# Merging the two layer-norm reciprocal-square-root chains on GpSimd into one call per step, and moving the embedding gather and the next sequences' statistics and normalisation to other points of the step

A Trainium2 kernel in raw Bass, reviewed for correctness before it was run.

## The reference

~~~python
import numpy as np
import jax
import jax.numpy as jnp
def _softmax(x, axis=-1):
    return jax.nn.softmax(x, axis=axis)
def _gelu(x):
    return jax.nn.gelu(x, approximate=True)
def _silu(x):
    return jax.nn.silu(x)
def _sigmoid(x):
    return jax.nn.sigmoid(x)
def _layernorm(x, axis=-1, eps=1e-05):
    m = jnp.mean(x, axis=axis, keepdims=True)
    v = jnp.var(x, axis=axis, keepdims=True)
    return (x - m) / jnp.sqrt(v + eps)
def _scatter_add(tgt, idx, src, axis=0):
    return tgt.at[idx].add(src)
def _segment_sum(src, seg, n):
    return jax.ops.segment_sum(src, seg, n)
kernel_name = 'mk_lm_tower_d1_tok_ids1024_r4_e734ad'
def setup_inputs(seed: int=0):
    np.random.seed(seed)
    _w = jnp.asarray
    def _rec_inputs():
        import jax
        import jax.numpy as jnp
        _rk = jax.random.key(seed)
        x = jax.random.randint(jax.random.fold_in(_rk, 1), (64, 256), 0, 12564, jnp.int32)
        return x
    x = _rec_inputs()
    def _L0_tok_setup():
        import jax, jax.numpy as jnp
        import numpy as np
        VOCAB = 50257
        EMBED = 256
        key = jax.random.key(seed)
        k1, k2 = jax.random.split(key)
        x = jax.random.randint(k1, (4, 1024), 0, VOCAB, dtype=jnp.int32)
        emb = jax.random.truncated_normal(k2, -3.0, 3.0, (VOCAB, EMBED), dtype=jnp.float32)
        return {'x': x, 'embeddings': emb}
    _L0_tok_all = _L0_tok_setup()
    _L0_tok_in = {k: v for k, v in _L0_tok_all.items() if k in ('embeddings',)}
    del _L0_tok_all
    def _L0_attn_setup():
        import jax, jax.numpy as jnp
        import numpy as np
        HIDDEN = 256
        HEADS = 16
        HEAD_DIM = HIDDEN // HEADS
        B, S = (4, 512)
        key = jax.random.key(seed)
        ks = jax.random.split(key, 10)
        scale = 1.0 / np.sqrt(HIDDEN)
        def lin(k):
            return jax.random.uniform(k, (HIDDEN, HIDDEN), jnp.float32, -scale, scale)
        return {'x': jax.random.normal(ks[0], (B, S, HIDDEN), jnp.float32), 'Wq': lin(ks[1]), 'bq': jnp.zeros((HIDDEN,), jnp.float32), 'Wk': lin(ks[2]), 'bk': jnp.zeros((HIDDEN,), jnp.float32), 'Wv': lin(ks[3]), 'bv': jnp.zeros((HIDDEN,), jnp.float32), 'Wo': lin(ks[4]), 'bo': jnp.zeros((HIDDEN,), jnp.float32), 'head_mask': jnp.ones((HEADS,), jnp.float32)}
    _L0_attn_all = _L0_attn_setup()
    _L0_attn_in = {k: v for k, v in _L0_attn_all.items() if k in ('Wq', 'bq', 'Wk', 'bk', 'Wv', 'bv', 'Wo', 'bo', 'head_mask')}
    del _L0_attn_all
    def _L0_ffn_setup():
        import jax, jax.numpy as jnp
        import numpy as np
        D_MODEL = 256
        EXPERT_DIM = 128
        N_EXPERTS = 8
        TOP_K = 2
        def _sq_relu(h):
            return jnp.square(jax.nn.relu(h))
        key = jax.random.key(seed)
        ks = jax.random.split(key, 6)
        s = 0.02
        x = jax.random.normal(ks[0], (2, 512, D_MODEL), dtype=jnp.float32)
        Ws1 = jax.random.normal(ks[1], (D_MODEL, EXPERT_DIM), dtype=jnp.float32) * s
        Ws2 = jax.random.normal(ks[2], (EXPERT_DIM, D_MODEL), dtype=jnp.float32) * s
        W1 = jax.random.normal(ks[3], (N_EXPERTS, D_MODEL, EXPERT_DIM), dtype=jnp.float32) * s
        W2 = jax.random.normal(ks[4], (N_EXPERTS, EXPERT_DIM, D_MODEL), dtype=jnp.float32) * s
        Wr = jax.random.normal(ks[5], (D_MODEL, N_EXPERTS), dtype=jnp.float32) * s
        return {'x': x, 'Ws1': Ws1, 'Ws2': Ws2, 'W1': W1, 'W2': W2, 'Wr': Wr}
    _L0_ffn_all = _L0_ffn_setup()
    _L0_ffn_in = {k: v for k, v in _L0_ffn_all.items() if k in ('Ws1', 'Ws2', 'W1', 'W2', 'Wr')}
    del _L0_ffn_all
    return {'x': x, 'L0_tok_embeddings': _L0_tok_in['embeddings'], 'L0_attn_Wq': _L0_attn_in['Wq'], 'L0_attn_bq': _L0_attn_in['bq'], 'L0_attn_Wk': _L0_attn_in['Wk'], 'L0_attn_bk': _L0_attn_in['bk'], 'L0_attn_Wv': _L0_attn_in['Wv'], 'L0_attn_bv': _L0_attn_in['bv'], 'L0_attn_Wo': _L0_attn_in['Wo'], 'L0_attn_bo': _L0_attn_in['bo'], 'L0_attn_head_mask': _L0_attn_in['head_mask'], 'L0_ffn_Ws1': _L0_ffn_in['Ws1'], 'L0_ffn_Ws2': _L0_ffn_in['Ws2'], 'L0_ffn_W1': _L0_ffn_in['W1'], 'L0_ffn_W2': _L0_ffn_in['W2'], 'L0_ffn_Wr': _L0_ffn_in['Wr']}
def reference(x, L0_tok_embeddings, L0_attn_Wq, L0_attn_bq, L0_attn_Wk, L0_attn_bk, L0_attn_Wv, L0_attn_bv, L0_attn_Wo, L0_attn_bo, L0_attn_head_mask, L0_ffn_Ws1, L0_ffn_Ws2, L0_ffn_W1, L0_ffn_W2, L0_ffn_Wr):
    import jax
    import jax.numpy as jnp
    def _L0_tok_ref(x, embeddings):
        import jax, jax.numpy as jnp
        import numpy as np
        VOCAB = 50257
        EMBED = 256
        return jnp.take(embeddings, x, axis=0)
    def _L0_attn_ref(x, Wq, bq, Wk, bk, Wv, bv, Wo, bo, head_mask):
        import jax, jax.numpy as jnp
        import numpy as np
        HIDDEN = 256
        HEADS = 16
        HEAD_DIM = HIDDEN // HEADS
        B, S = (4, 512)
        b, s, _ = x.shape
        q = (x @ Wq.T + bq).reshape(b, s, HEADS, HEAD_DIM)
        k = (x @ Wk.T + bk).reshape(b, s, HEADS, HEAD_DIM)
        v = (x @ Wv.T + bv).reshape(b, s, HEADS, HEAD_DIM)
        attn = jnp.einsum('bqhd,bkhd->bhqk', q, k) / np.sqrt(HEAD_DIM).astype(np.float32)
        attn = jax.nn.softmax(attn, axis=-1)
        attn = attn * head_mask[None, :, None, None]
        out = jnp.einsum('bhqk,bkhd->bqhd', attn, v).reshape(b, s, HIDDEN)
        return out @ Wo.T + bo
    def _L0_ffn_ref(x, Ws1, Ws2, W1, W2, Wr):
        import jax, jax.numpy as jnp
        import numpy as np
        D_MODEL = 256
        EXPERT_DIM = 128
        N_EXPERTS = 8
        TOP_K = 2
        def _sq_relu(h):
            return jnp.square(jax.nn.relu(h))
        shape = x.shape
        xf = x.reshape(-1, D_MODEL)
        out_shared = _sq_relu(xf @ Ws1) @ Ws2
        logits = xf @ Wr
        top_vals, top_idx = jax.lax.top_k(logits, TOP_K)
        rw = jax.nn.softmax(top_vals.astype(jnp.float32), axis=-1).astype(x.dtype)
        onehot = jax.nn.one_hot(top_idx, N_EXPERTS, dtype=x.dtype)
        prob = jnp.einsum('tk,tke->te', rw, onehot)
        prob = jnp.trunc(prob)
        h = _sq_relu(jnp.einsum('td,edf->tef', xf, W1))
        y = jnp.einsum('tef,efd->ted', h, W2)
        out_routed = jnp.einsum('ted,te->td', y, prob)
        return (out_shared + out_routed).reshape(shape)
    h = _L0_tok_ref(x, L0_tok_embeddings)
    h = h + _L0_attn_ref(_layernorm(h, axis=-1), L0_attn_Wq, L0_attn_bq, L0_attn_Wk, L0_attn_bk, L0_attn_Wv, L0_attn_bv, L0_attn_Wo, L0_attn_bo, L0_attn_head_mask)
    h = h + _L0_ffn_ref(_layernorm(h, axis=-1), L0_ffn_Ws1, L0_ffn_Ws2, L0_ffn_W1, L0_ffn_W2, L0_ffn_Wr)
    return h
_drawn_inputs = setup_inputs
def setup_inputs(seed=0):
    import zlib
    import numpy as np
    out = dict(_drawn_inputs(seed))
    spreads = {'L0_attn_bq': (0.0, 0.8),
     'L0_attn_bk': (0.0, 0.8),
     'L0_attn_bv': (0.0, 0.1),
     'L0_attn_bo': (0.0, 0.1)}
    factors = {'L0_attn_Wq': 5.558, 'L0_attn_Wk': 5.448}
    for name, (base, spread) in spreads.items():
        noise = np.random.default_rng([zlib.crc32(name.encode()), seed]).standard_normal(out[name].shape)
        drawn = base * np.exp(spread * noise) if base else spread * noise
        out[name] = jnp.asarray(drawn.astype(out[name].dtype))
    for name, factor in factors.items():
        out[name] = (out[name] * factor).astype(out[name].dtype)
    return out
~~~

## The kernel before

This version passed the check below.

Parts that the change does not touch are left out, as marked.

~~~python
import concourse.bass as bass
from concourse import mybir
from contextlib import ExitStack
F32 = mybir.dt.float32
F32R = mybir.dt.float32r
BF16 = mybir.dt.bfloat16
I32 = mybir.dt.int32
ALU = mybir.AluOpType
ACT = mybir.ActivationFunctionType
AX = mybir.AxisListType
P = 128
TERMS = [(0, 0), (0, 1), (0, 2), (1, 0), (1, 1), (2, 0)]
PIECES = (3, 2, 1)
EPS = 1e-5
def wait(eng, sem, value):
    if not isinstance(value, int) or value > 0:
        eng.wait_ge(sem, value)
def waits_apart(eng, held, *waits):
    if all(isinstance(value, int) for _, value in waits):
        for sem, value in waits:
            wait(eng, sem, value)
    else:
        waits = [(sem, eng.to_reg(value)) for sem, value in waits]
        eng.wait_ge(*held)
        for sem, value in waits:
            eng.wait_ge(sem, value)
def tower(nc, ids, emb, wq, bq, wk, bk, wv, bv, wo, bo, mask, ws1, ws2, w1, w2, wr, out):
    SEQS, TOK, D = out.shape
    HEADS = 16
    HD = D // HEADS
    CH = TOK // P
    DC = D // P
    HC = P // HD
    GH = 4
    F = ws1.shape[1]
    EXPERTS = wr.shape[1]
    ROWS = len(TERMS) * HD
    SROWS = ROWS + 2
    W = DC * TOK
    ctx = ExitStack()
    with ctx:
        def sb(name, shape, dt=F32):
            return ctx.enter_context(nc.sbuf_tensor(name, shape, dt))
        def bank(name):
            return ctx.enter_context(nc.psum_tensor(name, [P, W], F32))
        def sem(name):
            return ctx.enter_context(nc.semaphore(name))
        parts_dram = nc.dram_tensor("parts_dram", [2, 3, D, TOK], BF16, kind="Internal").ap()
        max_dram = nc.dram_tensor("max_dram", [2, 2, HEADS // 2 * TOK], BF16, kind="Internal").ap()
        sums_dram = nc.dram_tensor("sums_dram", [2, GH, DC * TOK], F32, kind="Internal").ap()
        inv_dram = nc.dram_tensor("inv_dram", [2 * GH, DC * TOK], F32, kind="Internal").ap()
        o_dram = nc.dram_tensor("o_dram", [2, GH, HD, DC * TOK], F32, kind="Internal").ap()
        z_dram = nc.dram_tensor("z_dram", [SEQS, TOK, D], F32, kind="Internal").ap()
        ident = sb("ident", [P, P])
        ids_sb = sb("ids_sb", [P, SEQS * CH], I32)
        ids_now = sb("ids_now", [P, CH], I32)
        wq_sb, wk_sb, wv_sb, wo_sb, wo_raw = (sb(n, [P, DC, D]) for n in ("wq_sb", "wk_sb", "wv_sb", "wo_sb", "wo_raw"))
        def halves(name, shape):
            return sb(name + "_hi", shape, F32R), sb(name + "_lo", shape, F32R)
        wq_2, wk_2, wv_2, wo_2 = (halves(n, [P, DC, D]) for n in ("wq", "wk", "wv", "wo"))
        bqk = sb("bqk", [P, 2 * DC])
        bv_sb = sb("bv_sb", [P, D])
        bo_sb = sb("bo_sb", [P, D])
        mask_sb = sb("mask_sb", [P, DC])
        ws1_sb = sb("ws1_sb", [P, DC, F])
        ws2_sb = sb("ws2_sb", [P, D])
        wr_sb = sb("wr_sb", [P, 3, DC, P])
        ws1_2, ws2_2, wr_2 = halves("ws1", [P, DC, F]), halves("ws2", [P, D]), halves("wr", [P, 3, DC, P])
        minus_half = sb("minus_half", [P, CH])
        x = sb("x", [P, 3, CH, D])
        stat1, mv1 = sb("stat1", [P, CH, 6]), sb("mv1", [P, CH, 2])
        rs1 = sb("rs1", [P, 5, CH])
        xn = sb("xn", [P, CH, D])
        xT_2 = halves("xT", [P, DC, TOK])
        qk = sb("qk", [P, 2, DC, TOK])
        qk_rest = sb("qk_rest", [P, 2, DC, TOK])
        parts = sb("parts", [P, 2, 3, DC, TOK], BF16)
        stack_q = [sb(f"stack_q{i}", [P, HEADS, TOK], BF16) for i in range(3)]
        stack_k = [sb(f"stack_k{i}", [P, HEADS, TOK], BF16) for i in range(3)]
        stacks = (stack_q, stack_k)
        v = sb("v", [P, 3, CH, HEADS, 2 * HD])
# ... lines 82 to 84 left out
        oT = sb("oT", [P, 2, DC, TOK])
        sums = sb("sums", [P, HEADS * TOK // P])
        inv_sums = sb("inv_sums", [P, HEADS * TOK // P])
        inv_wide = sb("inv_wide", [P, DC, TOK])
        o_packed = sb("o_packed", [P, DC, TOK])
        o_turned = sb("o_turned", [P, DC, TOK])
        o_2 = halves("o", [P, DC, TOK])
        xb = sb("xb", [P, 3, CH, D])
        h1 = sb("h1", [P, CH, D])
        stat2, mv2 = sb("stat2", [P, CH, 6]), sb("mv2", [P, CH, 2])
        rs2 = sb("rs2", [P, 5, CH])
        z = sb("z", [P, CH, D])
        zT_2 = halves("zT", [P, DC, TOK])
        zT = sb("zT", [P, DC, TOK])
        hid_relu = sb("hid_relu", [P, TOK])
        hid = sb("hid", [P, TOK])
        hid_2 = halves("hid", [P, TOK])
        lgT = sb("lgT", [P, TOK])
        top = sb("top", [P, 3, CH, 8])
        weight = sb("weight", [P, CH])
        o_sb = sb("o_sb", [P, CH, D])
        logits = sb("logits", [P, SEQS * CH, EXPERTS])
        gap = sb("gap", [P, SEQS * CH])
        first_w = sb("first_w", [P, 4, SEQS * CH])
        best = sb("best", [P, SEQS * CH])
        prob = sb("prob", [P, SEQS * CH, EXPERTS])
        any_p = sb("any_p", [P, P])
        flag_f = sb("flag_f", [1, 1])
# ... lines 113 to 123 left out
        ones_made, v_ones_made = sem("ones_made"), sem("v_ones_made")
        zeros_made = sem("zeros_made")
        wo_masked = sem("wo_masked")
        qkv_hi, qkv_lo = sem("qkv_hi"), sem("qkv_lo")
        w_hi, w_lo = sem("w_hi"), sem("w_lo")
        ids_picked = sem("ids_picked")
        x_in = sem("x_in")
        xb_done = sem("xb_done")
        ln1_stats = sem("ln1_stats")
        ln1_chain = sem("ln1_chain")
        xn_done = sem("xn_done")
        xT_ready = sem("xT_ready")
        xT_hi, xT_lo = sem("xT_hi_done"), sem("xT_lo_done")
        q_ready, k_ready, v_ready = sem("q_ready"), sem("k_ready"), sem("v_ready")
        qk_done = sem("qk_done")
        part0_done = sem("part0_done")
        rest_done = [sem("q_rest_done"), sem("k_rest_done")]
        part1_done = sem("part1_done")
        part2_done = sem("part2_done")
# ... lines 143 to 152 left out
        oT_done = sem("oT_done")
        sums_out, o_out = sem("sums_out"), sem("o_out")
        sums_in, inv_done = sem("sums_in"), sem("inv_done")
        inv_out, inv_in = sem("inv_out"), sem("inv_in")
        o_in = sem("o_in")
        o_turned_done = sem("o_turned_done")
        o_hi, o_lo = sem("o_hi_done"), sem("o_lo_done")
        h1_ready, h1_done = sem("h1_ready"), sem("h1_done")
        ln2_stats = sem("ln2_stats")
        ln2_chain = sem("ln2_chain")
        z_done = sem("z_done")
        z_out = sem("z_out")
        zT_ready, zT_hi, zT_lo = sem("zT_ready"), sem("zT_hi_done"), sem("zT_lo_done")
        hid_ready, relu_done, hid_done = sem("hid_ready"), sem("relu_done"), sem("hid_done")
        hid_hi, hid_lo = sem("hid_hi_done"), sem("hid_lo_done")
        lg_ready, lg_done = sem("lg_ready"), sem("lg_done")
        lg_turned, lg_kept, gap_done = sem("lg_turned"), sem("lg_kept"), sem("gap_done")
        top_done = sem("top_done")
        y_ready, y_done = sem("y_ready"), sem("y_done")
# ... lines 172 to 178 left out
        STEPS = SEQS + 4
        FIRST = 5
        LAST = FIRST + (SEQS - 2 - FIRST) // 3 * 3
        def stages(t):
            return tuple(0 <= t - lag < SEQS for lag in range(5))
        def steps(eng, step):
            for t in range(FIRST):
                step(t, t % 3, stages(t), True)
            with eng.Fori(FIRST, LAST - 2, 3) as t:
                for i in range(3):
                    step(t + i if i else t, (FIRST + i) % 3, (True,) * 5, False)
            for t in range(LAST, STEPS):
                step(t, t % 3, stages(t), True)
        held = (consts_made, CONSTS)
        def each_sequence(eng, body):
            body(0)
            with eng.Fori(1, SEQS) as s:
                body(s)
        def rest(eng, t, which):
# ... lines 198 to 209 left out
        def _(sp):
# ... lines 211 to 224 left out
            for j in range(3):
                sp.dma_start(wr_sb[:, j, :, 32 * j:32 * j + EXPERTS], wr.rearrange(chunks, p=P)).then_inc(weights_in, 16)
            def step(t, turn, on, edge):
                a, b, c, d, e = on
                if d:
                    s = t - 3
                    waits_apart(sp, held, (oT_done, 2 * s + 2), (sums_in, 16 * s), (o_in, 16 * s))
                    sp.dma_start(sums_dram.rearrange("g i n -> i g n"),
                                 oT[HD::P // GH, :, :, :].rearrange("i g c n -> i g (c n)")).then_inc(sums_out, 16)
# ... lines 234 to 237 left out
                if d:
                    waits_apart(sp, held, (sums_out, 16 * s + 16), (inv_done, s))
                    sp.dma_start(sums[:, :], sums_dram.rearrange("g i (k n) -> (g i k) n", n=HEADS * TOK // P)).then_inc(sums_in, 16)
                if e:
                    wait(sp, z_done, CH * (t - 3))
                    sp.dma_start(z_dram[bass.ds(t - 4, 1), :, :].rearrange("o (c p) n -> p (o c) n", p=P), z[:, :, :]).then_inc(z_out, 16)
                if d:
                    waits_apart(sp, held, (o_out, GH * 16 * s + GH * 16), (o_turned_done, s))
                    sp.dma_start(o_packed[:, :, :].rearrange("p c n -> p (c n)"), o_dram.rearrange("g i r n -> (g i r) n")).then_inc(o_in, 16)
                    waits_apart(sp, held, (inv_done, s + 1), (inv_in, 16 * s))
                    sp.dma_start(inv_dram.rearrange("k (m n) -> (k m) n", n=HEADS * TOK // P), inv_sums[:, :]).then_inc(inv_out, 16)
                def save_parts(which):
                    waits_apart(sp, held, (stacked[which], 16 * len(PIECES) * t), (part2_done, 2 * t + which + 1))
                    sp.dma_start(parts_dram[which].rearrange("k (c p) n -> p k c n", p=P),
                                 parts[:, which, :, :, :]).then_inc(parts_out[which], 16)
                def load_stack(which):
                    waits_apart(sp, held, (parts_out[which], 16 * t + 16), (t_ready, HEADS * (t - 2)))
                    src = parts_dram[which].rearrange("k (d h) n -> d k (h n)", d=HD)
                    dst = stacks[which][turn][:, :, :].rearrange("r h n -> r (h n)")
                    row = 0
                    for part, terms in enumerate(PIECES):
                        rows = src[:, part:part + 1, :].broadcast_to([HD, terms, HEADS * TOK]) if which == 0 else src[:, 0:terms, :]
                        sp.dma_start(dst[row:row + terms * HD, :], rows).then_inc(stacked[which], 16)
                        row += terms * HD
                if a:
# ... lines 263 to 278 left out
            steps(sp, step)
            sp.wait_ge(out_out, 16 * SEQS)
            sp.wait_ge(z_out, 16 * SEQS)
        @block.gpsimd
        def _(pool):
            def constants():
                pool.memset(ident[:, :], 0.0).then_inc(consts_made, 1)
                pool.wait_ge(consts_made, 1)
                pool.affine_select(out=ident[:, :], in_=ident[:, :], compare_op=ALU.not_equal, fill=1.0, base=0,
                                   pattern=[[-1, P]], channel_multiplier=1).then_inc(consts_made, 1)
                pool.memset(minus_half[:, :], -0.5).then_inc(consts_made, 1)
                pool.wait_ge(consts_made, CONSTS)
            def zeros():
# ... lines 292 to 295 left out
                pool.memset(lgT[:, :], 0.0).then_inc(zeros_made, 1)
            def gather(s, turn):
                wait(pool, x_in, 16 * CH * s)
                pool.tensor_copy(ids_now[:, :], ids_sb[:, bass.ds(CH * s, CH)]).then_inc(ids_picked, 1)
                waits_apart(pool, held, (ids_picked, s + 1), (xb_done, s - 2), (xn_done, CH * (s - 2)))
                for c in range(CH):
                    pool.indirect_dma_start(out=x[:, turn, c, :], out_offset=None, in_=emb,
                                            in_offset=bass.IndirectOffsetOnAxis(ap=ids_now[:, c:c + 1], axis=0)
                                            ).then_inc(x_in, 16)
            def rsqrt(s, mv, rs, stats, chain, used):
                waits_apart(pool, held, (stats, 2 * CH * (s + 1)), (used, CH * s))
                ve, y, yy, f, r = (rs[:, i, :] for i in range(5))
                pool.tensor_scalar(ve, mv[:, :, 1], EPS, None, ALU.add).then_inc(chain, 1)
                wait(pool, chain, 6 * s + 1)
                pool.tensor_tensor(y, ve, minus_half[:, :], ALU.pow).then_inc(chain, 1)
                wait(pool, chain, 6 * s + 2)
                pool.tensor_tensor(yy, y, y, ALU.mult).then_inc(chain, 1)
                wait(pool, chain, 6 * s + 3)
                pool.tensor_tensor(f, yy, ve, ALU.mult).then_inc(chain, 1)
                waits_apart(pool, held, (chain, 6 * s + 4))
                pool.tensor_scalar(yy, f, -0.5, 1.5, ALU.mult, ALU.add).then_inc(chain, 1)
                wait(pool, chain, 6 * s + 5)
                pool.tensor_tensor(r, y, yy, ALU.mult).then_inc(chain, 1)
            def third_part(t, which):
                wait(pool, part1_done, 2 * t + which + 1)
                wait(pool, parts_out[which], 16 * t)
                wait(pool, rest_done[which], t + 1)
                pool.tensor_tensor(parts[:, which, 2, :, :], qk_rest[:, which, :, :], parts[:, which, 1, :, :],
                                   ALU.subtract).then_inc(part2_done, 1)
            def step(t, turn, on, edge):
                a, b, c, d, e = on
                if b:
                    s = t - 1
                    if edge and t == 1:
                        pool.wait_ge(weights_in, 16 * WEIGHTS)
                    wait(pool, h1_done, s - 2)
                    wait(pool, x_in, 16 * CH * (s + 1))
                    for ch in range(CH):
                        ins = pool.tensor_tensor(xb[:, (turn - 1) % 3, ch, :], x[:, (turn - 1) % 3, ch, :], bo_sb[:, :], ALU.add)
                    ins.then_inc(xb_done, 1)
                if e:
                    rsqrt(t - 4, mv2, rs2, ln2_stats, ln2_chain, z_done)
                if a:
                    third_part(t, 0)
                    rest(pool, t, 1)
                    third_part(t, 1)
                if e:
                    wait(pool, relu_done, t - 3)
                    wait(pool, hid_lo, t - 4)
                    pool.tensor_tensor(hid[:, :], hid_relu[:, :], hid_relu[:, :], ALU.mult).then_inc(hid_done, 1)
                    wait(pool, hid_hi, t - 3)
                    wait(pool, hid_done, t - 3)
                    wait(pool, y_ready, t - 4)
                    pool.tensor_tensor(hid_2[1][:, :], hid[:, :], hid_2[0][:, :].bitcast(F32), ALU.subtract).then_inc(hid_lo, 1)
                if d:
                    s = t - 3
                    wait(pool, inv_in, 16 * (s + 1))
                    wait(pool, o_in, 16 * (s + 1))
                    wait(pool, o_hi, s)
                    pool.tensor_tensor(o_turned[:, :, :], o_packed[:, :, :], inv_wide[:, :, :], ALU.mult).then_inc(o_turned_done, 1)
                if d:
                    wait(pool, o_hi, t - 2)
                    wait(pool, o_turned_done, t - 2)
                    wait(pool, h1_ready, t - 3)
                    pool.tensor_tensor(o_2[1][:, :, :], o_turned[:, :, :], o_2[0][:, :, :].bitcast(F32), ALU.subtract).then_inc(o_lo, 1)
                if not edge or t + 1 < SEQS:
                    rsqrt(t + 1, mv1, rs1, ln1_stats, ln1_chain, xn_done)
                if not edge or t + 2 < SEQS:
                    gather(t + 2, (turn + 2) % 3)
            constants()
            pool.wait_ge(ids_in, 16)
            gather(0, 0)
            zeros()
            rsqrt(0, mv1, rs1, ln1_stats, ln1_chain, xn_done)
            gather(1, 1)
            steps(pool, step)
        @block.scalar
        def _(act):
            act.wait_ge(qkv_in, 16 * QKV)
            act.wait_ge(consts_made, CONSTS)
            for w, w_2 in ((wq_sb, wq_2), (wk_sb, wk_2), (wv_sb, wv_2)):
                act.activation(w_2[0][:, :, :], w[:, :, :], ACT.Copy).then_inc(qkv_hi, 1)
            def first_max_part(s, half):
                wait(act, max_turned, 2 * s + half + 1)
# ... lines 380 to 390 left out
            def take_qk(s, which, bank):
# ... lines 392 to 395 left out
                for ch in range(DC):
                    for dst, done in ((qk[:, which, ch, :], qk_done), (parts[:, which, 0, ch, :], part0_done)):
                        act.activation(dst, bank[:, ch * TOK:(ch + 1) * TOK], ACT.Identity,
                                       bias=bqk[:, which * DC + ch:which * DC + ch + 1]).then_inc(done, 1)
            def step(t, turn, on, edge):
                a, b, c, d, e = on
                if edge and t == 2:
                    act.wait_ge(wo_masked, DC)
                    act.activation(wo_2[0][:, :, :], wo_sb[:, :, :], ACT.Copy).then_inc(w_hi, 1)
# ... lines 405 to 407 left out
                for h in range(HEADS):
# ... lines 409 to 447 left out
                    if h == 11 and e:
                        wait(act, lg_ready, t - 3)
                        at = 32 * ((turn + 1) % 3)
                        if edge and t == 4:
                            act.wait_ge(zeros_made, ZEROS)
                        if turn == 2:
                            wait(act, lg_turned, t - 2)
                        act.activation(lgT[at:at + 32, :], g_bank[0][at:at + 32, 0:TOK], ACT.Copy).then_inc(lg_done, 1)
                    if h == 3 and c:
                        save_max(t - 2, 1)
# ... lines 458 to 461 left out
            steps(act, step)
            act.wait_ge(gap_done, SEQS + 2)
            act.activation(first_w[:, 0, :], gap[:, :], ACT.Exp).then_inc(route_exp, 1)
            act.wait_ge(flag_done, 1)
# ... lines 466 to 472 left out
                        act.activation(hid_relu[:, :], g_bank[1][:, 0:TOK], ACT.Relu).then_inc(e_relu_done, 1)
                        act.wait_ge(e_relu_done, s * EXPERTS + (e + 1))
                        act.activation(hid[:, :], hid_relu[:, :], ACT.Square).then_inc(e_hid_done, 1)
                each_sequence(act, route_one)
        @block.vector
        def _(dve):
            for i in range(3):
                dve.memset(v[:, i, :, :, HD:2 * HD], 1.0).then_inc(v_ones_made, 1)
            dve.wait_ge(consts_made, CONSTS)
            def statistics(src, s, stat, mv, stats, chain, before=None):
                wait(dve, chain, 6 * s)
                for ch in range(CH):
                    dve.bn_stats(stat[:, ch, :], src[:, ch, :]).then_inc(stats, 1)
                for ch in range(CH):
                    waits_apart(dve, held, (stats, 2 * CH * s + ch + 1))
                    dve.bn_aggr(mv[:, ch, :], stat[:, ch, :]).then_inc(stats, 1)
            def norm(dst, src, s, mv, rs, stats, chain, done):
                wait(dve, chain, 6 * (s + 1))
                wait(dve, stats, 2 * CH * (s + 1))
                for ch in range(CH):
                    dve.tensor_scalar(dst[:, ch, :], src[:, ch, :], mv[:, ch, 0:1], rs[:, 4, ch:ch + 1],
                                      ALU.subtract, ALU.mult).then_inc(done, 1)
            def norm_x_1(s, turn):
                wait(dve, x_in, 16 * CH * (s + 1))
                statistics(x[:, turn, :, :], s, stat1, mv1, ln1_stats, ln1_chain)
            def norm_x_2(s, turn):
                wait(dve, xT_ready, s)
                norm(xn, x[:, turn, :, :], s, mv1, rs1, ln1_stats, ln1_chain, xn_done)
            def second_max_part(s, half):
                wait(dve, max_hi, 2 * s + half + 1)
                dve.tensor_tensor(max_parts[half][:, 1, :], g_bank[1][0:HEADS, 0:P], max_parts[half][:, 0, :],
                                  ALU.subtract).then_inc(max_lo, 1)
            def step(t, turn, on, edge):
                a, b, c, d, e = on
                if edge and t == 0:
                    dve.wait_ge(qkv_in, 16 * QKV)
                    for i in range(3):
                        dve.memset(stack_k[i][ROWS:SROWS, :, :], 1.0).then_inc(ones_made, 1)
                if edge and t == 2:
                    dve.wait_ge(w_hi, 4)
                    for w, (hi, lo) in ((wo_sb[:, :, :], (x[:, :, :] for x in wo_2)), (ws1_sb[:, :, :], (x[:, :, :] for x in ws1_2)),
# ... lines 514 to 516 left out
                        dve.tensor_tensor(lo, w, hi.bitcast(F32), ALU.subtract).then_inc(w_lo, 1)
                if edge and t == 1:
                    dve.wait_ge(zeros_made, ZEROS)
                    dve.wait_ge(weights_in, 16 * WEIGHTS)
                    for ch in range(DC):
                        dve.tensor_scalar(wo_sb[:, ch, :], wo_raw[:, ch, :], mask_sb[:, ch:ch + 1], None, ALU.mult).then_inc(wo_masked, 1)
                for h in range(HEADS):
                    if h == 11 and b:
# ... lines 525 to 530 left out
                    if b:
# ... lines 532 to 534 left out
                        wait(dve, max_turned, 2 * (t - 1) + half - 1)
                        at = (h % 8) * CH
                        dve.tensor_reduce(neg_max[half][:, at:at + CH], s_bank[h % 2][:, :].rearrange("p (c n) -> p c n", c=CH),
                                          AX.X, ALU.max, negate=True).then_inc(max_done, 1)
                    if h == 0 and e:
                        s = t - 4
                        wait(dve, h1_ready, s + 1)
                        wait(dve, xb_done, s + 1)
                        wait(dve, y_done, s)
                        dve.tensor_tensor(h1[:, :, :], g_bank[1][:, :].rearrange("p (c n) -> p c n", c=CH),
                                          xb[:, (turn - 4) % 3, :, :], ALU.add).then_inc(h1_done, 1)
                    if h == 2 and c:
                        second_max_part(t - 2, 1)
                    if h == 1 and e:
                        wait(dve, h1_done, t - 3)
                        statistics(h1[:, :, :], t - 4, stat2, mv2, ln2_stats, ln2_chain)
                    if h == 4 and e:
                        wait(dve, zT_ready, t - 4)
                        wait(dve, z_out, 16 * (t - 4))
                        norm(z, h1[:, :, :], t - 4, mv2, rs2, ln2_stats, ln2_chain, z_done)
                    if h == 7 and e:
                        wait(dve, zT_hi, t - 3)
                        wait(dve, lg_ready, t - 4)
                        dve.tensor_tensor(zT_2[1][:, :, :], g_bank[0][:, :].rearrange("p (c n) -> p c n", c=DC),
                                          zT_2[0][:, :, :].bitcast(F32), ALU.subtract).then_inc(zT_lo, 1)
                    for which in range(2):
                        if h == (5, 7)[which] and a:
                            if which == 0:
                                rest(dve, t, 0)
# ... lines 564 to 571 left out
                    if h == 8 and a:
                        wait(dve, v_ready, t + 1)
                        wait(dve, pv_ready, 4 * (t - 2))
                        for ch in range(CH):
                            ins = dve.tensor_tensor(v[:, turn, ch, :, 0:HD],
                                                    g_bank[1][:, ch * D:(ch + 1) * D].rearrange("p (h e) -> p h e", e=HD),
                                                    bv_sb[:, :].rearrange("p (h e) -> p h e", e=HD), ALU.add)
                        ins.then_inc(v_done, 1)
                    if h == 12 and e and turn == 1:
                        s = t - 4
                        waits_apart(dve, held, (lg_turned, s + 3))
                        have = range(2, 3) if edge and t == 4 else range(3)
                        for j in have:
                            for ch in range(CH):
                                ins = dve.max(top[:, j, ch, :], g_bank[0][:, ch * P + 32 * j:ch * P + 32 * j + EXPERTS])
                        ins.then_inc(top_done, 3)
                        j, n = have[0], len(have)
                        kept = bass.ds(CH * (s + 1 - n), CH * n)
                        dve.tensor_copy(logits[:, kept, :].rearrange("p (j c) e -> p j c e", c=CH),
                                        g_bank[0][:, 0:CH * P].rearrange("p (c j e) -> p j c e", c=CH, j=P // 32)[:, j:3, :, 0:EXPERTS]
                                        ).then_inc(lg_kept, 3)
                        wait(dve, top_done, s + 3)
                        dve.tensor_tensor(gap[:, kept].rearrange("p (j c) -> p j c", c=CH), top[:, j:3, :, 1], top[:, j:3, :, 0],
                                          ALU.subtract).then_inc(gap_done, 3)
                    if h == 9 and (not edge or t + 1 < SEQS):
                        norm_x_1(t + 1, (turn + 1) % 3)
                    if h == 15 and (not edge or t + 1 < SEQS):
                        norm_x_2(t + 1, (turn + 1) % 3)
                    if h == 14 and e:
                        wait(dve, y_ready, t - 3)
                        wait(dve, out_out, 16 * (t - 4))
                        dve.tensor_tensor(o_sb[:, :, :], g_bank[0][:, :].rearrange("p (c n) -> p c n", c=CH), h1[:, :, :],
                                          ALU.add).then_inc(y_done, 1)
            norm_x_1(0, 0)
            for w, w_2 in ((wq_sb, wq_2), (wk_sb, wk_2), (wv_sb, wv_2)):
                dve.wait_ge(qkv_hi, 3)
                dve.tensor_tensor(w_2[1][:, :, :], w[:, :, :], w_2[0][:, :, :].bitcast(F32), ALU.subtract).then_inc(qkv_lo, 1)
            norm_x_2(0, 0)
            steps(dve, step)
            n = [0]
            def link(ins):
                n[0] += 1
                ins.then_inc(route, 1)
                dve.wait_ge(route, n[0])
            dve.wait_ge(route_exp, 1)
            link(dve.tensor_scalar(first_w[:, 1, :], first_w[:, 0, :], 1.0, None, ALU.add))
            link(dve.reciprocal(first_w[:, 2, :], first_w[:, 1, :]))
            link(dve.tensor_scalar(first_w[:, 3, :], first_w[:, 2, :], 1.0, None, ALU.is_ge))
            link(dve.tensor_reduce(any_p[:, 0:1], first_w[:, 3, :], AX.X, ALU.max))
            dve.wait_ge(flag_turned, 1)
# ... lines 622 to 625 left out
            with dve.If(flag > 0):
                link(dve.tensor_reduce(best[:, :], logits[:, :, :], AX.X, ALU.max))
                link(dve.tensor_tensor(prob[:, :, :], logits[:, :, :],
                                       best[:, :].unsqueeze(2).broadcast_to([P, SEQS * CH, EXPERTS]), ALU.is_ge))
                link(dve.tensor_tensor(prob[:, :, :], prob[:, :, :],
                                       first_w[:, 3, :].unsqueeze(2).broadcast_to([P, SEQS * CH, EXPERTS]), ALU.mult))
                def route_one(s):
                    dve.wait_ge(e_o_in, s * 16 + 16)
                    for e in range(EXPERTS):
                        dve.wait_ge(e_y_ready, s * EXPERTS + (e + 1))
                        for ch in range(CH):
# ... lines 637 to 641 left out
                            dve.scalar_tensor_tensor(out=o_sb[:, ch, :], in0=g_bank[0][:, ch * D:(ch + 1) * D],
                                                     scalar=weight[:, ch:ch + 1], in1=o_sb[:, ch, :],
                                                     op0=ALU.mult, op1=ALU.add).then_inc(e_added, 1)
                each_sequence(dve, route_one)
            assert n[0] == ROUTE
        @block.tensor
        def _(pe):
            pe.wait_ge(consts_made, CONSTS)
            pe.wait_ge(qkv_lo, 3)
            def turn_tile(bank, src, last_sem):
                for dc in range(DC):
                    for ch in range(CH):
                        at = dc * TOK + ch * P
                        ins = pe.transpose(bank[:, at:at + P], src[:, ch, dc * P:(dc + 1) * P], ident[:, :])
                ins.then_inc(last_sem, 1)
            def product(out, left, right, chunks):
# ... lines 658 to 666 left out
            def scores(s, h, turn):
                if h == 0:
                    for done in stacked:
                        wait(pe, done, 16 * len(PIECES) * (s + 1))
                wait(pe, max_done, HEADS * s + h - 1)
                for ch in range(CH):
                    ins = pe.matmul(s_bank[h % 2][:, ch * TOK:(ch + 1) * TOK],
                                    stack_q[turn][0:ROWS, h, ch * P:(ch + 1) * P], stack_k[turn][0:ROWS, h, :],
                                    start=True, stop=True)
                ins.then_inc(s_ready, 1)
            def scores_turned(s, h, turn):
# ... lines 678 to 680 left out
                for ch in range(CH):
                    ins = pe.matmul(t_bank[h % 2][:, ch * TOK:(ch + 1) * TOK],
                                    stack_k[turn][0:SROWS, h, ch * P:(ch + 1) * P], stack_q[turn][0:SROWS, h, :],
                                    start=True, stop=True)
                ins.then_inc(t_ready, 1)
            def attend(s, g, turn):
                wait(pe, exp_done, HEADS * s + GH * (g + 1))
                wait(pe, oT_done, 2 * s + g // 2 - 1)
                if g == 0:
                    wait(pe, v_done, s + 1)
                at = (g % 2) * TOK
                for ch in range(CH):
                    for i in range(GH):
                        h = GH * g + i
                        ins = pe.matmul(o_bank[g // 2][32 * i:32 * i + 32, at:at + TOK], v[:, turn, ch, h, :],
                                        probs[:, h % 8, ch, :], start=(ch == 0), stop=(ch == CH - 1),
                                        skip_group_check=True)
                ins.then_inc(pv_ready, 1)
            def turn_max(s, half):
                wait(pe, max_done, HEADS * s + 8 * (half + 1))
                pe.transpose(g_bank[1][:, 0:P], neg_max[half][:, :], ident[:, :]).then_inc(max_turned, 1)
            def step(t, turn, on, edge):
                a, b, c, d, e = on
                b0, b1 = g_bank
                if edge and t == 2:
                    pe.wait_ge(ones_made, 3)
                    pe.wait_ge(v_ones_made, 3)
                if edge and t == 3:
                    pe.wait_ge(w_lo, 4)
                for h in range(HEADS):
                    if b:
                        scores(t - 1, h, (turn - 1) % 3)
                    if h == 0:
                        wait(pe, y_done, t - 4)
                        if edge:
                            wait(pe, part0_done, 2 * DC * min(t, SEQS))
                        if a:
                            wait(pe, xn_done, CH * (t + 1))
                            turn_tile(b0, xn, xT_ready)
                    if c:
                        scores_turned(t - 2, h, (turn - 2) % 3)
                    if h == 1:
# ... lines 723 to 725 left out
                        if edge:
                            wait(pe, max_lo, min(2 * t - 3, 2 * SEQS))
                            wait(pe, v_done, min(t, SEQS))
                        if c:
                            turn_max(t - 2, 1)
# ... lines 731 to 741 left out
                    if h == 5 and e:
                        if a:
                            wait(pe, part0_done, 2 * DC * t + DC)
                        wait(pe, z_done, CH * (t - 3))
                        turn_tile(b0, z, zT_ready)
                    if h in (7, 8) and a:
# ... lines 748 to 790 left out
            steps(pe, step)
            pe.wait_ge(lg_kept, SEQS + 2)
            pe.wait_ge(route, 4)
            pe.transpose(g_bank[0][:, 0:P], any_p[:, :], ident[:, :]).then_inc(flag_turned, 1)
# ... lines 795 to 817 left out
        def _(sp):
            sp.wait_ge(flag_done, 1)
            flag = sp.value_load(flag_i[0:1, 0:1], min_val=0, max_val=1)
            with sp.If(flag > 0):
# ... lines 822 to 831 left out
                each_sequence(sp, route_one)
                sp.wait_ge(e_out, SEQS * 16)
QKV = 6
WEIGHTS = 8
CONSTS = 3
ZEROS = 5
ROUTE = 8
_ORDER = ["ids", "emb", "wq", "bq", "wk", "bk", "wv", "bv", "wo", "bo", "mask", "ws1", "ws2", "w1", "w2", "wr"]
def kernel(x, L0_tok_embeddings, L0_attn_Wq, L0_attn_bq, L0_attn_Wk, L0_attn_bk, L0_attn_Wv, L0_attn_bv,
# ... lines 841 to 864 left out
    for name in _ORDER:
        arrays[f"in_{name}"] = data[name]
        args.append(nc.dram_tensor(f"in_{name}", data[name].shape, mb.dt.from_np(data[name].dtype), kind="ExternalInput").ap())
    out = nc.dram_tensor("out_0", (seqs, tok, d), mb.dt.float32, kind="ExternalOutput").ap()
# ... lines 869 to 872 left out
~~~

## The change

The pipelined tower ran two short GpSimd chains per step, one for the first layer norm's variance and one for the second's. The change puts both sets of statistics side by side in `mv` and `rs`, so one six-instruction chain serves sequence t+1's first norm and sequence t-4's second norm, counted by a single semaphore `ln_chain`. VectorE takes statistics two sequences ahead (`norm_x_1(t + 2)` at h 13) and normalises at h 10. GpSimd issues the gather for t+2 near the start of the step, so the tail of its step no longer holds up the next normalisation.

~~~diff
--- before.py
+++ after.py
@@ -65,12 +65,13 @@
         ws1_sb = sb("ws1_sb", [P, DC, F])
         ws2_sb = sb("ws2_sb", [P, D])
         wr_sb = sb("wr_sb", [P, 3, DC, P])
         ws1_2, ws2_2, wr_2 = halves("ws1", [P, DC, F]), halves("ws2", [P, D]), halves("wr", [P, 3, DC, P])
-        minus_half = sb("minus_half", [P, CH])
+        minus_half = sb("minus_half", [P, 2 * CH])
         x = sb("x", [P, 3, CH, D])
-        stat1, mv1 = sb("stat1", [P, CH, 6]), sb("mv1", [P, CH, 2])
-        rs1 = sb("rs1", [P, 5, CH])
+        stat1 = sb("stat1", [P, CH, 6])
+        mv = sb("mv", [P, 2 * CH, 2])
+        rs = sb("rs", [P, 5, 2 * CH])
         xn = sb("xn", [P, CH, D])
         xT_2 = halves("xT", [P, DC, TOK])
         qk = sb("qk", [P, 2, DC, TOK])
         qk_rest = sb("qk_rest", [P, 2, DC, TOK])
@@ -90,10 +91,9 @@
         o_turned = sb("o_turned", [P, DC, TOK])
         o_2 = halves("o", [P, DC, TOK])
         xb = sb("xb", [P, 3, CH, D])
         h1 = sb("h1", [P, CH, D])
-        stat2, mv2 = sb("stat2", [P, CH, 6]), sb("mv2", [P, CH, 2])
-        rs2 = sb("rs2", [P, 5, CH])
+        stat2 = sb("stat2", [P, CH, 6])
         z = sb("z", [P, CH, D])
         zT_2 = halves("zT", [P, DC, TOK])
         zT = sb("zT", [P, DC, TOK])
         hid_relu = sb("hid_relu", [P, TOK])
@@ -129,9 +129,9 @@
         ids_picked = sem("ids_picked")
         x_in = sem("x_in")
         xb_done = sem("xb_done")
         ln1_stats = sem("ln1_stats")
-        ln1_chain = sem("ln1_chain")
+        ln_chain = sem("ln_chain")
         xn_done = sem("xn_done")
         xT_ready = sem("xT_ready")
         xT_hi, xT_lo = sem("xT_hi_done"), sem("xT_lo_done")
         q_ready, k_ready, v_ready = sem("q_ready"), sem("k_ready"), sem("v_ready")
@@ -158,9 +158,8 @@
         o_turned_done = sem("o_turned_done")
         o_hi, o_lo = sem("o_hi_done"), sem("o_lo_done")
         h1_ready, h1_done = sem("h1_ready"), sem("h1_done")
         ln2_stats = sem("ln2_stats")
-        ln2_chain = sem("ln2_chain")
         z_done = sem("z_done")
         z_out = sem("z_out")
         zT_ready, zT_hi, zT_lo = sem("zT_ready"), sem("zT_hi_done"), sem("zT_lo_done")
         hid_ready, relu_done, hid_done = sem("hid_ready"), sem("relu_done"), sem("hid_done")
@@ -301,22 +300,26 @@
                 for c in range(CH):
                     pool.indirect_dma_start(out=x[:, turn, c, :], out_offset=None, in_=emb,
                                             in_offset=bass.IndirectOffsetOnAxis(ap=ids_now[:, c:c + 1], axis=0)
                                             ).then_inc(x_in, 16)
-            def rsqrt(s, mv, rs, stats, chain, used):
-                waits_apart(pool, held, (stats, 2 * CH * (s + 1)), (used, CH * s))
-                ve, y, yy, f, r = (rs[:, i, :] for i in range(5))
-                pool.tensor_scalar(ve, mv[:, :, 1], EPS, None, ALU.add).then_inc(chain, 1)
-                wait(pool, chain, 6 * s + 1)
-                pool.tensor_tensor(y, ve, minus_half[:, :], ALU.pow).then_inc(chain, 1)
-                wait(pool, chain, 6 * s + 2)
-                pool.tensor_tensor(yy, y, y, ALU.mult).then_inc(chain, 1)
-                wait(pool, chain, 6 * s + 3)
-                pool.tensor_tensor(f, yy, ve, ALU.mult).then_inc(chain, 1)
-                waits_apart(pool, held, (chain, 6 * s + 4))
-                pool.tensor_scalar(yy, f, -0.5, 1.5, ALU.mult, ALU.add).then_inc(chain, 1)
-                wait(pool, chain, 6 * s + 5)
-                pool.tensor_tensor(r, y, yy, ALU.mult).then_inc(chain, 1)
+            def rsqrt(t, of_x, of_h1):
+                n = 6 * (t + 1)
+                waits = [(ln1_stats, 2 * CH * (t + 2))] if of_x else []
+                waits += [(ln2_stats, 2 * CH * (t - 3))] if of_h1 else []
+                waits_apart(pool, held, *waits)
+                now = slice(0 if of_x else CH, 2 * CH if of_h1 else CH)
+                ve, y, yy, f, r = (rs[:, i, now] for i in range(5))
+                pool.tensor_scalar(ve, mv[:, now, 1], EPS, None, ALU.add).then_inc(ln_chain, 1)
+                wait(pool, ln_chain, n + 1)
+                pool.tensor_tensor(y, ve, minus_half[:, now], ALU.pow).then_inc(ln_chain, 1)
+                wait(pool, ln_chain, n + 2)
+                pool.tensor_tensor(yy, y, y, ALU.mult).then_inc(ln_chain, 1)
+                wait(pool, ln_chain, n + 3)
+                pool.tensor_tensor(f, yy, ve, ALU.mult).then_inc(ln_chain, 1)
+                waits_apart(pool, held, (ln_chain, n + 4))
+                pool.tensor_scalar(yy, f, -0.5, 1.5, ALU.mult, ALU.add).then_inc(ln_chain, 1)
+                wait(pool, ln_chain, n + 5)
+                pool.tensor_tensor(r, y, yy, ALU.mult).then_inc(ln_chain, 1)
             def third_part(t, which):
                 wait(pool, part1_done, 2 * t + which + 1)
                 wait(pool, parts_out[which], 16 * t)
                 wait(pool, rest_done[which], t + 1)
@@ -332,10 +335,11 @@
                     wait(pool, x_in, 16 * CH * (s + 1))
                     for ch in range(CH):
                         ins = pool.tensor_tensor(xb[:, (turn - 1) % 3, ch, :], x[:, (turn - 1) % 3, ch, :], bo_sb[:, :], ALU.add)
                     ins.then_inc(xb_done, 1)
-                if e:
-                    rsqrt(t - 4, mv2, rs2, ln2_stats, ln2_chain, z_done)
+                rsqrt(t, not edge or t + 1 < SEQS, e)
+                if not edge or t + 2 < SEQS:
+                    gather(t + 2, (turn + 2) % 3)
                 if a:
                     third_part(t, 0)
                     rest(pool, t, 1)
                     third_part(t, 1)
@@ -357,18 +361,14 @@
                     wait(pool, o_hi, t - 2)
                     wait(pool, o_turned_done, t - 2)
                     wait(pool, h1_ready, t - 3)
                     pool.tensor_tensor(o_2[1][:, :, :], o_turned[:, :, :], o_2[0][:, :, :].bitcast(F32), ALU.subtract).then_inc(o_lo, 1)
-                if not edge or t + 1 < SEQS:
-                    rsqrt(t + 1, mv1, rs1, ln1_stats, ln1_chain, xn_done)
-                if not edge or t + 2 < SEQS:
-                    gather(t + 2, (turn + 2) % 3)
             constants()
             pool.wait_ge(ids_in, 16)
             gather(0, 0)
+            gather(1, 1)
             zeros()
-            rsqrt(0, mv1, rs1, ln1_stats, ln1_chain, xn_done)
-            gather(1, 1)
+            rsqrt(-1, True, False)
             steps(pool, step)
         @block.scalar
         def _(act):
             act.wait_ge(qkv_in, 16 * QKV)
@@ -478,27 +478,27 @@
         def _(dve):
             for i in range(3):
                 dve.memset(v[:, i, :, :, HD:2 * HD], 1.0).then_inc(v_ones_made, 1)
             dve.wait_ge(consts_made, CONSTS)
-            def statistics(src, s, stat, mv, stats, chain, before=None):
-                wait(dve, chain, 6 * s)
+            def statistics(src, s, stat, at, stats, chain):
+                wait(dve, ln_chain, chain)
                 for ch in range(CH):
                     dve.bn_stats(stat[:, ch, :], src[:, ch, :]).then_inc(stats, 1)
                 for ch in range(CH):
                     waits_apart(dve, held, (stats, 2 * CH * s + ch + 1))
-                    dve.bn_aggr(mv[:, ch, :], stat[:, ch, :]).then_inc(stats, 1)
-            def norm(dst, src, s, mv, rs, stats, chain, done):
-                wait(dve, chain, 6 * (s + 1))
+                    dve.bn_aggr(mv[:, at + ch, :], stat[:, ch, :]).then_inc(stats, 1)
+            def norm(dst, src, s, at, stats, chain, done):
+                wait(dve, ln_chain, chain)
                 wait(dve, stats, 2 * CH * (s + 1))
                 for ch in range(CH):
-                    dve.tensor_scalar(dst[:, ch, :], src[:, ch, :], mv[:, ch, 0:1], rs[:, 4, ch:ch + 1],
+                    dve.tensor_scalar(dst[:, ch, :], src[:, ch, :], mv[:, at + ch, 0:1], rs[:, 4, at + ch:at + ch + 1],
                                       ALU.subtract, ALU.mult).then_inc(done, 1)
             def norm_x_1(s, turn):
                 wait(dve, x_in, 16 * CH * (s + 1))
-                statistics(x[:, turn, :, :], s, stat1, mv1, ln1_stats, ln1_chain)
+                statistics(x[:, turn, :, :], s, stat1, 0, ln1_stats, 6 * s)
             def norm_x_2(s, turn):
                 wait(dve, xT_ready, s)
-                norm(xn, x[:, turn, :, :], s, mv1, rs1, ln1_stats, ln1_chain, xn_done)
+                norm(xn, x[:, turn, :, :], s, 0, ln1_stats, 6 * (s + 1), xn_done)
             def second_max_part(s, half):
                 wait(dve, max_hi, 2 * s + half + 1)
                 dve.tensor_tensor(max_parts[half][:, 1, :], g_bank[1][0:HEADS, 0:P], max_parts[half][:, 0, :],
                                   ALU.subtract).then_inc(max_lo, 1)
@@ -546,13 +546,13 @@
                     if h == 2 and c:
                         second_max_part(t - 2, 1)
                     if h == 1 and e:
                         wait(dve, h1_done, t - 3)
-                        statistics(h1[:, :, :], t - 4, stat2, mv2, ln2_stats, ln2_chain)
+                        statistics(h1[:, :, :], t - 4, stat2, CH, ln2_stats, 6 * (t + 1))
                     if h == 4 and e:
                         wait(dve, zT_ready, t - 4)
                         wait(dve, z_out, 16 * (t - 4))
-                        norm(z, h1[:, :, :], t - 4, mv2, rs2, ln2_stats, ln2_chain, z_done)
+                        norm(z, h1[:, :, :], t - 4, CH, ln2_stats, 6 * (t + 2), z_done)
                     if h == 7 and e:
                         wait(dve, zT_hi, t - 3)
                         wait(dve, lg_ready, t - 4)
                         dve.tensor_tensor(zT_2[1][:, :, :], g_bank[0][:, :].rearrange("p (c n) -> p c n", c=DC),
@@ -592,12 +592,12 @@
                                         ).then_inc(lg_kept, 3)
                         wait(dve, top_done, s + 3)
                         dve.tensor_tensor(gap[:, kept].rearrange("p (j c) -> p j c", c=CH), top[:, j:3, :, 1], top[:, j:3, :, 0],
                                           ALU.subtract).then_inc(gap_done, 3)
-                    if h == 9 and (not edge or t + 1 < SEQS):
-                        norm_x_1(t + 1, (turn + 1) % 3)
-                    if h == 15 and (not edge or t + 1 < SEQS):
+                    if h == 10 and (not edge or t + 1 < SEQS):
                         norm_x_2(t + 1, (turn + 1) % 3)
+                    if h == 13 and (not edge or t + 2 < SEQS):
+                        norm_x_1(t + 2, (turn + 2) % 3)
                     if h == 14 and e:
                         wait(dve, y_ready, t - 3)
                         wait(dve, out_out, 16 * (t - 4))
                         dve.tensor_tensor(o_sb[:, :, :], g_bank[0][:, :].rearrange("p (c n) -> p c n", c=CH), h1[:, :, :],
@@ -606,8 +606,9 @@
             for w, w_2 in ((wq_sb, wq_2), (wk_sb, wk_2), (wv_sb, wv_2)):
                 dve.wait_ge(qkv_hi, 3)
                 dve.tensor_tensor(w_2[1][:, :, :], w[:, :, :], w_2[0][:, :, :].bitcast(F32), ALU.subtract).then_inc(qkv_lo, 1)
             norm_x_2(0, 0)
+            norm_x_1(1, 1)
             steps(dve, step)
             n = [0]
             def link(ins):
                 n[0] += 1
~~~

## The check

The check is the build for the chip, then a run in the instruction-level simulator with its race detector on. The run must end, and the outputs must be finite and agree with the reference within bounds. The ways it can end:

A. it passes
B. a data race: two accesses to the same memory (SBUF, PSUM or DRAM) that nothing orders, a PSUM bank conflict among them
C. a semaphore race: a wait that different increments can meet, or an increment or clear that is not ordered with a wait and can change what the wait sees
D. deadlock or hang: instructions wait on each other for ever, whether the build finds the cycle, the simulator stops, or the run times out
E. NaN or inf turns up in an output or on the way
F. wrong values: finite, but they differ from the reference by more than the check allows
G. a read of memory that was never written or still holds another tile's data, or an access out of bounds
H. the build refuses the kernel: no space, an operand or instruction that the hardware rules do not allow, or a check of the builder such as low-precision accumulation
I. the chip stops the program with an error

## The review, before the run

Sizes: SEQS=64, CH=2, steps t=0..67. The loop covers t=5..61; steps 0..4 and 62..67 are unrolled with integers.

**Chain counts.** `rsqrt(-1, True, False)` has n=0 and ends at 6. `rsqrt(t)` has `n = 6 * (t + 1)` and ends at 6(t+2). It runs in every step: `of_x` holds for t≤62 and `e` for t≥4, so the slice is never empty and no count is skipped. `norm_x_2(t+1)` waits for 6(t+2), which is rsqrt(t). `norm(z, …, 6 * (t + 2), …)` waits for the same call. Both match.

**Statistics counts.** rsqrt(t) waits for `ln1_stats` 4(t+2), reached by norm_x_1(t+1) in VectorE step t-1 at h 13 (in the prologue for t=0). It waits for `ln2_stats` 4(t-3), reached at h 1 of step t. At t=62 the wait is 256, reached by norm_x_1(63) in step 61. From t=63 only columns CH:2CH are touched.

**`mv`.** VectorE writes it and GpSimd reads it. norm_x_1(s) waits for `6 * s`, the end of rsqrt(s-2), which read the previous x columns. The h1 statistics wait for 6(t+1), the end of rsqrt(t-1). The mean columns are read by VectorE's own earlier `norm`, and each `bn_aggr` waits for a `bn_stats` increment that stands behind that read, in order. Safe.

**`rs` after the `used` wait was dropped.** rsqrt(t) overwrites the x columns that norm_x_2(t) read at h 10 of step t-1. The awaited `ln1_stats` increment comes from h 13 of that step, later in the same VectorE stream. The h1 columns were read at h 4 of step t-1, before the awaited h 1 of step t. In-order completion is already relied on where only the last `ins` increments `v_done`. Both statistics calls also waited for 6(t+1), so the previous chain's reads of `y` and `yy` are finished.

**`x` slots.** gather(t+2) reuses the slot of sequence t-1. It waits for `xb_done` ≥ t, produced just above in the same step, and `xn_done` ≥ 2t, from norm_x_2(t-1) in step t-2. `ids_now` is rewritten only after `x_in` ≥ 32(t+2), so one gather is in flight and `x_in` multiples of 32 are unambiguous.

**Initialisation and shapes.** `minus_half` is widened and its memset covers the whole tile. `mv[:, now, 1]`, `rs[:, i, now]` and `minus_half[:, now]` agree in width. Arithmetic per element is unchanged.

**Deadlock.** VectorE h 10 and h 13 of step t need GpSimd's start of step t. That needs VectorE h 1 of step t and h 13 of step t-1, plus GpSimd's tail of step t-1. The h 4 norm already imposed that tail. For t<4 there is no `e`, and the tail of steps 0..2 has no `d` work. The old h 15 wait needed the tail of the same step, so the new one is weaker. Prologue: gather(0), gather(1), zeros, rsqrt(-1), against norm_x_1(0), norm_x_2(0), norm_x_1(1). No cycle.

**Least trusted place.** The old norm_x_2 at h 15 also ordered VectorE, and through `xn_done` TensorE, behind GpSimd's step up to the end of its last `rsqrt`. That is gone.

- `g_bank[0]` at the next h 0: `y_done` comes from h 14. Before step 5, `part0_done` is awaited explicitly.
- `g_bank[1]` at h 1: `y_done` covers h 11 in the loop; `max_lo` and `v_done` are awaited at the edges.
- `s_bank` and `neg_max`: explicit `max_done` and `max_turned`.
- `qk_rest[:, 0]`, read by third_part(t) and rewritten at h 5 of step t+1: with `e`, the h 4 wait covers it. In steps 1..3 it goes through scores' `stacked` wait, `parts_out` and `part2_done`, then q's readiness.
- `hid` and `o_2`: their own semaphores, as far as shown. The bodies of `rest` and `take_qk` are not shown, so some doubt remains.

Chances: A 82%, B 8%, C 1%, D 4%, E 1%, F 1%, G 1%, H 1%, I 1%.

Forecast: A

## The result

The version passed the check.

## Why

The pass means the build, the run to its end, the race detector and the comparison all came out clean. No earlier try and no run with a part left out is shown. The explanation below is read from the code.

**One counter for both norms.** The calls run for t = -1, 0, …, 67, and each adds exactly six to `ln_chain`. `n = 6 * (t + 1)` is therefore the count at entry, and 6(t + 2) the count at exit. The x norm at h 10 of step t has s = t + 1 and waits for `6 * (s + 1)`. The h1 norm waits for `6 * (t + 2)`. Both values are the end of the same call. Had the h1 norm kept its old `6 * (s + 1)` with s = t - 4, the wait would ask for 6(t - 3). That value is long past, so `norm` could read `rs` before the chain wrote it. Not run.

**No step without a call.** The x half is live up to t = 62 and the h1 half from t = 4 on. The slice is never empty, so the counter never falls behind the formula. The loop covers t = 5 to 61, because `LAST` is 62. The look-ahead `norm_x_1(t + 2, …)` and `gather(t + 2, …)` therefore reach sequence 63 and no further.

**`rs` without the `used` wait.** rsqrt(t) overwrites the columns that the x norm read at h 10 of step t - 1. GpSimd waits for `(ln1_stats, 2 * CH * (t + 2))`. The last of those increments comes from h 13 of step t - 1, behind that norm in VectorE's queue (for t = 0 both stand in the prologue, in the same order). The h1 columns were read at h 4 of step t - 1, and the awaited `ln2_stats` increments come from h 1 of step t.

**`mv`.** The order of h 10 and h 13, with the wait on `stats` ahead of each `bn_aggr`, also protects the means. The x norm reads `mv[:, at + ch, 0:1]` for sequence t + 1, and only then does `norm_x_1(t + 2, …)` overwrite those columns. Statistics placed at h 9 would have handed the norm the means of the wrong sequence. In the calls before t = 4, which await no `ln2_stats` from h 1 of step t, they would also have taken away the named order on the x columns of `rs`. Not run. GpSimd's own reads of `mv` are over before either overwrite, because `statistics` waits on `ln_chain` first.

**The earlier gather.** gather(t + 2) fills the slot of sequence t - 1. `xb_done` must reach t, which the addition just above it supplies. `xn_done` must reach 2t, from the norm in step t - 2. `ids_now` is rewritten only after `x_in` shows the previous gather complete.

**No cycle.** Of GpSimd's step t, the waits at VectorE's h 10 and h 13 name the `rsqrt` and the gather near its start; h 10 also waits for TensorE's `xT_ready`. That start needs VectorE work no later than h 1 of step t, and GpSimd's tail of step t - 1. Before the change VectorE already needed that tail at h 15 of step t - 1 (up to t = 63) and at h 4 of step t (from t = 4).

**Not settled.** Several bodies are left out above, among them `rest`, `take_qk` and parts of TensorE's step. That their buffers tolerate the looser timing rests on the pass, not on lines that can be quoted. The pass is a simulator run, and it does not measure whether the step became shorter.

## On a chip

A simulator pass leaves open whether VectorE's later `ln1_stats` and `ln2_stats` increments cover the earlier norm's reads of `rs` on silicon. The Trainium skill's page "VectorE: DVE Perf Modes" warns that a same-engine read-after-write needs a semaphore; here the same-engine order is a read followed by a later instruction's increment, a case the page does not measure. The accuracy of GpSimd's `ALU.pow` on a chip is supported by nothing shown, and the change leaves that operation as it was for each element.

## The review in hindsight

The forecast was right. The step that decided it was replacing the deleted `used` wait by a named order: "The awaited `ln1_stats` increment comes from h 13 of that step, later in the same VectorE stream." Together with the count that every rsqrt(t) ends at 6(t + 2), this closed two of the places where merging the chains could have gone wrong. The review also asked what else the old h 15 norm had been ordering, and followed the banks and `qk_rest` from there.

One small weakness is that the `mv` paragraph settles the means with "in order. Safe." It does not say that this depends on h 10 coming before h 13, the same fact that its `rs` paragraph uses for the x columns. It names norm_x_1(63) in step 61, but it does not say that this is the loop's last trip, so that neither look-ahead by two passes sequence 63, although it gives the range t=5..61 from which this follows. The doubt left for bodies not printed was fair.

## What to carry to other kernels

When two chains are merged under one semaphore, write the count at entry and at exit of every call, including the prologue and the steps where only one half is live, and compare each wait with it. When a wait is deleted, name the increment that is to stand in for it, and, where that increment sits on a later compute instruction, check that the protected compute read stands before it in the reading engine's code order (an increment on a nop or a DMA does not by itself cover such a read); whether code order is enough on a chip is a further question. When work moves within a pipelined step, list what the old position also ordered, and check the last loop trip of any look-ahead.
